# A change to a kernel

A Trainium2 kernel in raw Bass. Each change is traced through the code before it is run; then its result is given, and at the end why.

## The inputs

The reference program's inputs, by name, type and shape:

~~~text
x: float32 [16, 256, 128]
ctx_512: float32 [16, 64, 64]
g_xattn: float32 [2]
g_ffn: float32 [2]
L0_xattn_Wk: float32 [128, 128]
L0_xattn_bk: float32 [128]
L0_xattn_Wq: float32 [128, 128]
L0_xattn_bq: float32 [128]
L0_xattn_Wv: float32 [128, 128]
L0_xattn_bv: float32 [128]
L0_xattn_Wck: float32 [64, 128]
L0_xattn_bck: float32 [128]
L0_xattn_Wcq: float32 [128, 128]
L0_xattn_bcq: float32 [128]
L0_xattn_Wcv: float32 [64, 128]
L0_xattn_bcv: float32 [128]
L0_xattn_Wp: float32 [128, 128]
L0_xattn_bp: float32 [128]
L0_ffn_W_fc: float32 [512, 128]
L0_ffn_b_fc: float32 [512]
L0_ffn_A_fc: float32 [16, 128]
L0_ffn_B_fc: float32 [512, 16]
L0_ffn_W_proj: float32 [128, 512]
L0_ffn_b_proj: float32 [128]
L0_ffn_A_proj: float32 [16, 512]
L0_ffn_B_proj: float32 [128, 16]
L1_xattn_ln1_g: float32 [128]
L1_xattn_ln1_b: float32 [128]
L1_xattn_ln2_g: float32 [128]
L1_xattn_ln2_b: float32 [128]
L1_xattn_a1_wq: float32 [16, 128, 32]
L1_xattn_a1_wk: float32 [16, 128, 32]
L1_xattn_a1_wv: float32 [16, 128, 32]
L1_xattn_a1_li1_w: float32 [512, 128]
L1_xattn_a1_li1_b: float32 [128]
L1_xattn_a1_lnx_g: float32 [128]
L1_xattn_a1_lnx_b: float32 [128]
L1_xattn_a1_lny_g: float32 [128]
L1_xattn_a1_lny_b: float32 [128]
L1_xattn_a1_ln3_g: float32 [128]
L1_xattn_a1_ln3_b: float32 [128]
L1_xattn_a1_li2_w: float32 [128, 512]
L1_xattn_a1_li2_b: float32 [512]
L1_xattn_a1_li3_w: float32 [512, 128]
L1_xattn_a1_li3_b: float32 [128]
L1_xattn_a2_wq: float32 [16, 128, 32]
L1_xattn_a2_wk: float32 [16, 64, 32]
L1_xattn_a2_wv: float32 [16, 64, 32]
L1_xattn_a2_li1_w: float32 [512, 128]
L1_xattn_a2_li1_b: float32 [128]
L1_xattn_a2_lnx_g: float32 [128]
L1_xattn_a2_lnx_b: float32 [128]
L1_xattn_a2_lny_g: float32 [64]
L1_xattn_a2_lny_b: float32 [64]
L1_xattn_a2_ln3_g: float32 [128]
L1_xattn_a2_ln3_b: float32 [128]
L1_xattn_a2_li2_w: float32 [128, 512]
L1_xattn_a2_li2_b: float32 [512]
L1_xattn_a2_li3_w: float32 [512, 128]
L1_xattn_a2_li3_b: float32 [128]
L1_ffn_gate_w: float32 [8, 128]
L1_ffn_gate_b: float32 [8]
L1_ffn_w1: float32 [8, 512, 128]
L1_ffn_b1: float32 [8, 512]
L1_ffn_w2: float32 [8, 128, 512]
L1_ffn_b2: float32 [8, 128]
~~~

## The kernel

This version passes the check below. Parts that the changes do not touch are left out, as marked.

~~~python
from contextlib import ExitStack
import concourse.bass as bass
from concourse import mybir
P = 128
B, S, C = 16, 256, 128
TC, CC = 64, 64
H = 16
SB = S // P
UNITS = H // 2
QUADS = H // 4
EPS = 1e-5
MASKED = -1e30
EXPERTS, HID = 8, 512
W1_COLS = HID + HID // P
MT = 512
MB = MT // P
MSTEPS = B * S // MT
FC = HID // P
# ... lines 19 to 28 left out
class Count:
    def __init__(self, sem):
        self.sem, self.n = sem, 0
    def inc(self, ins, by=1):
        ins.then_inc(self.sem, by)
        self.n += by
class Step:
    def __init__(self, n, reg=None, start=0):
        self.n, self.reg, self.start = n, reg, start
# ... lines 38 to 51 left out
    def row(self, eng):
        return self.n if self.reg is None else eng.snap(self.reg * 2 + self.n)
class Signal:
    def __init__(self, sem, base):
        self.sem, self.base = sem, base
    def due(self, step, fn):
        v = step.count(fn)
        return None if v is None else v + self.base
    def at(self, step, fn):
        v = self.due(step, fn)
        assert v is not None
        return v
def apart(eng, k, step):
    if step.reg is not None:
        eng.sem_inc(k.through)
def pipeline(eng, steps, body):
    for n in range(4):
        body(Step(n))
    with eng.Fori(2, steps // 2 - 1) as i:
        body(Step(0, i, 2))
        body(Step(1, i, 2))
    body(Step(steps - 2))
    body(Step(steps - 1))
class Attention:
# ... lines 76 to 81 left out
    def __init__(self, k, name, kind, D, mask, src, base, dst, ctx, ctx_norm, w):
        self.name, self.kind, self.D, self.mask = name, kind, D, mask
        self.src, self.base, self.dst, self.ctx, self.ctx_norm = src, base, dst, ctx, ctx_norm
# ... lines 85 to 91 left out
        self.nv = 2 if kind == "self" and self.G == 4 else 1
        self.slots = self.SLOTS[(kind, self.G)]
# ... lines 94 to 100 stand in the diff
        each = dict(x_in=16, base_in=16, stored=16, stats=1, aggr=1, eps_in=1, rstd=1, wn=1, t_full=1, side=1, qk_full=G,
                    q_ready=G, km_ready=G, v_full=self.nv, v_ready=self.nv, s_full=U, max_ready=U, exp_done=U,
                    tr_full=turned, pt_ready=copied, pv_done=QUADS if kind == "self" else 2, num_saved=self.regions,
                    rden=1, rx=1, r_full=G, ot=G, y_full=1, res=1, biased=1)
        if kind == "self":
            each.update(odd_pt_ready=copied)
# ... lines 107 to 123 left out
        at = 5 if step.reg is not None else step.n
        return [(kind, i, step + (b - at)) for (v, kind, i, b) in self.pieces(at) if v == u]
    def before(self, step, u, kind, i):
        at = 5 if step.reg is not None else step.n
# ... lines 128 to 154 left out
def sync_attention(sp, a):
    k, s = a.k, a.s
    def load_x(b):
        row = b.row(sp)
        if (due := s["x_in"].due(b, lambda t: 16 * t)) is not None:
            sp.wait_ge(s["x_in"].sem, due)
            apart(sp, k, b)
        if (due := s["wn"].due(b, lambda t: t - 1)) is not None:
            sp.wait_ge(s["wn"].sem, due)
            apart(sp, k, b)
        sp.dma_start(k.x_in[:, b.parity], a.src[row].rearrange("(k p) c -> p k c", p=P)).then_inc(s["x_in"].sem, 16)
# ... lines 166 to 175 left out
                    sp.wait_ge(s["t_full"].sem, due)
                    apart(sp, k, b)
            sp.dma_start(k.ctx_in[:, b.parity], a.ctx[row]).then_inc(s["ctx_in"].sem, 16)
    def load_base(b):
        row = b.row(sp)
        if (due := s["base_in"].due(b, lambda t: 16 * t)) is not None:
            sp.wait_ge(s["base_in"].sem, due)
# ... lines 183 to 186 left out
        sp.dma_start(k.base_in[:, b.parity], a.base[row].rearrange("(k p) c -> p k c", p=P)).then_inc(s["base_in"].sem, 16)
    def store(b):
        row = b.row(sp)
# ... lines 190 to 197 left out
    def body(t):
        if t.n < B - 2 or t.reg is not None:
            load_x(t + 2)
        load_base(t)
        if t.reg is None and t.n < 4:
            for dst, src in a.weights_ahead[t.n::4]:
                sp.dma_start(dst, src).then_inc(a.loaded_ahead, 16)
        if t.n > 0 or t.reg is not None:
            store(t + -1)
# ... lines 207 to 209 left out
def tensor_attention(pe, a):
    k, s, w = a.k, a.s, a.w
    def piece(t, u, kind, i, b):
# ... lines 213 to 218 left out
        if kind == "T":
# ... lines 220 to 223 left out
            pe.wait_ge(s["wn"].sem, s["wn"].at(b, lambda x: x + 1))
            for blk in range(SB):
                last = pe.transpose(bank[:, blk * P:(blk + 1) * P], k.wn[:, b.parity, blk], k.ident[:, :])
            if a.kind == "cross":
                src = k.cn if a.ctx_norm else k.ctx_in
                last = pe.transpose(bank[0:CC, 256:256 + TC], src[:, b.parity], k.ident[0:TC, 0:TC])
            last.then_inc(s["t_full"].sem, 1)
# ... lines 231 to 299 left out
    def self_values(b, q):
# ... lines 301 to 304 left out
        reg = q if r > 1 else 0
# ... lines 306 to 325 left out
        half, blk = c // 2, c % 2
# ... lines 327 to 371 left out
        last = t.reg is None and t.n == B - 1
# ... lines 373 to 433 left out
        act.mul(k.km[:, b.parity, h], k.kT[:, a.keys_at(b, a.group(v))], w["own"][:, h % a.HG:h % a.HG + 1]).then_inc(s["odd_km_ready"].sem, 1)
# ... lines 435 to 475 left out
        last = t.reg is None and t.n == B - 1
# ... lines 477 to 499 left out
def vector_norm_stats(dve, k, s, x, stats, aggr, names, b, blocks):
    for blk in range(blocks):
        last = dve.bn_stats(stats[:, blk], x[:, blk])
    last.then_inc(s[names[0]].sem, 1)
    dve.wait_ge(s[names[0]].sem, s[names[0]].at(b, lambda t: t + 1))
    apart(dve, k, b)
    for blk in range(blocks):
        last = dve.bn_aggr(aggr[:, blk], stats[:, blk])
    last.then_inc(s[names[1]].sem, 1)
def vector_attention(dve, a):
    k, s, w = a.k, a.s, a.w
    def norm_stats(b):
        dve.wait_ge(s["x_in"].sem, s["x_in"].at(b, lambda t: 16 * (t + 1)))
# ... lines 513 to 517 left out
    def norm(b):
        dve.wait_ge(s["rstd"].sem, s["rstd"].at(b, lambda t: t + 1))
        if (due := s["t_full"].due(b, lambda t: t - 1)) is not None:
            dve.wait_ge(s["t_full"].sem, due)
        for blk in range(SB):
            last = dve.tensor_scalar(k.wn[:, b.parity, blk], k.x_in[:, b.parity, blk], k.aggr[:, b.parity, blk, 0:1],
                                     k.rstd[:, b.parity, blk:blk + 1], ALU.subtract, ALU.mult)
        last.then_inc(s["wn"].sem, 1)
        if a.ctx_norm:
            dve.wait_ge(s["crstd"].sem, s["crstd"].at(b, lambda t: t + 1))
            dve.tensor_scalar(k.cn[:, b.parity], k.ctx_in[:, b.parity], k.caggr[:, b.parity, 0, 0:1],
                              k.crstd[:, b.parity, 0:1], ALU.subtract, ALU.mult).then_inc(s["cn"].sem, 1)
    def piece(kind, i, b):
        bank = a.bank(kind, i)
        if kind == "T":
            dve.wait_ge(s["t_full"].sem, s["t_full"].at(b, lambda x: x + 1))
# ... lines 534 to 550 left out
        if kind == "Q":
# ... lines 552 to 571 left out
            own = w["own"][:, :].unsqueeze(2).to_broadcast([P, n, TC])
# ... lines 573 to 608 left out
            dve.wait_ge(s["biased"].sem, s["biased"].at(b, lambda x: x + 1))
# ... lines 610 to 613 left out
    def own_keys(b, v):
# ... lines 615 to 618 left out
        own = w["own"][:, h % a.HG:h % a.HG + 1]
# ... lines 620 to 657 left out
        for blk in range(SB):
# ... lines 659 to 701 left out
def gpsimd_attention(pool, a):
    k, s, w = a.k, a.s, a.w
    def rstd(b):
        pool.wait_ge(s["aggr"].sem, s["aggr"].at(b, lambda t: t + 1))
        if (due := s["wn"].due(b, lambda t: t - 1)) is not None:
            pool.wait_ge(s["wn"].sem, due)
        pool.tensor_tensor(k.vareps[:, b.parity], k.aggr[:, b.parity, :, 1], k.eps[0:k.vareps.shape[0], 0:k.vareps.shape[2]], ALU.add).then_inc(s["eps_in"].sem, 1)
        pool.wait_ge(s["eps_in"].sem, s["eps_in"].at(b, lambda t: t + 1))
        pool.tensor_tensor(k.rstd[:, b.parity], k.vareps[:, b.parity], k.minus_half[:, 0:SB], ALU.pow).then_inc(s["rstd"].sem, 1)
        if a.ctx_norm:
# ... lines 712 to 714 left out
            pool.tensor_tensor(k.cvareps[:, b.parity], k.caggr[:, b.parity, :, 1], k.eps[0:k.cvareps.shape[0], 0:k.cvareps.shape[2]], ALU.add).then_inc(s["ceps"].sem, 1)
# ... lines 716 to 718 left out
    def bias(b):
        pool.wait_ge(s["base_in"].sem, s["base_in"].at(b, lambda t: 16 * (t + 1)))
        if (due := s["res"].due(b, lambda t: t - 1)) is not None:
            pool.wait_ge(s["res"].sem, due)
        pool.tensor_tensor(k.base_sum[:, b.parity], k.base_in[:, b.parity],
                           w["o_bias"].unsqueeze(1).to_broadcast([P, SB, C]), ALU.add).then_inc(s["biased"].sem, 1)
    def mask(b, u):
        pool.wait_ge(s["exp_done"].sem, s["exp_done"].at(b, lambda x: UNITS * x + u + 1))
        apart(pool, k, b)
        for n in range(2):
            blocks = k.probs[:, u % 2, n].rearrange("p (q t) -> p q t", t=P)[:, 0:4:3]
            last = pool.affine_select(out=blocks, in_=blocks, compare_op=ALU.is_ge, fill=0.0, base=-1,
                                      pattern=[[0, 2], [1, P]], channel_multiplier=-1)
        last.then_inc(s["masked"].sem, 1)
# ... lines 733 to 738 stand in the diff
    def body(t):
        n = a.nslots
        bias(t)
        for u in range(n):
            if a.mask == "after" and (u + 2 < n or exists(t, 1)):
                mask(t if u + 2 < n else t + 1, u + 2 if u + 2 < n else u + 2 - n)
            if u == n - 2 and exists(t, 2):
                rstd(t + 2)
    pipeline(pool, B, body)
class Mlp:
    def __init__(self, k, name, src, also, after, dst, keep, start, w):
        self.k, self.name, self.src, self.also, self.after = k, name, src, also, after
        self.dst, self.keep, self.start, self.w = dst, keep, start, w
        each = dict(x_in=16, stored=16, stats=1, aggr=1, eps_in=1, rstd=1, wn=1, t_full=1, xt=1, h_full=FC, gelu=FC,
# ... lines 753 to 758 stand in the diff
            each.update(both=1, also_in=16)
        if start is not None:
            each.update(start_in=16)
        self.s = k.signals(each, MSTEPS)
def mlp_rows(x, row):
    return x.rearrange("(m n) s c -> m (n s) c", n=MT // S)[row].rearrange("(k p) c -> p k c", p=P)
def sync_mlp(sp, m):
    k, s = m.k, m.s
    def load(t):
        row = t.row(sp)
        if (due := s["x_in"].due(t, lambda x: 16 * x)) is not None:
            sp.wait_ge(s["x_in"].sem, due)
            apart(sp, k, t)
        if (due := s["biased"].due(t, lambda x: x - 1)) is not None:
            sp.wait_ge(s["biased"].sem, due)
            apart(sp, k, t)
        if (due := s["wn"].due(t, lambda x: x - 1)) is not None:
            sp.wait_ge(s["wn"].sem, due)
            apart(sp, k, t)
        sp.dma_start(k.mx[:, t.parity], mlp_rows(m.src, row)).then_inc(s["x_in"].sem, 16)
# ... lines 779 to 783 left out
    def load_start(t):
        row = t.row(sp)
# ... lines 786 to 792 left out
    def store(t):
        row = t.row(sp)
# ... lines 795 to 809 left out
    def body(t):
        if m.start is not None:
            load_start(t)
        if t.reg is not None or t.n + 2 < MSTEPS:
            load(t + 2)
        if t.reg is not None or t.n > 0:
            store(t + -1)
    pipeline(sp, MSTEPS, body)
    store(Step(MSTEPS - 1))
    if m.keep is not None:
        sp.wait_ge(s["kept"].sem, s["kept"].base + 16 * MSTEPS)
    sp.wait_ge(s["stored"].sem, s["stored"].base + 16 * MSTEPS)
def tensor_mlp(pe, m):
    k, s, w = m.k, m.s, m.w
    def turn(t):
        pe.wait_ge(s["wn"].sem, s["wn"].at(t, lambda x: x + 1))
        if (due := s["xt"].due(t, lambda x: x)) is not None:
            pe.wait_ge(s["xt"].sem, due)
        for blk in range(MB):
            last = pe.transpose(k.misc[:, blk * P:(blk + 1) * P], k.mwn[:, t.parity, blk], k.ident[:, :])
        last.then_inc(s["t_full"].sem, 1)
    def body(t):
        pe.wait_ge(s["xt"].sem, s["xt"].at(t, lambda x: x + 1))
        for f in range(FC):
            if (due := s["gelu"].due(t, lambda x: FC * (x - 1) + f + 1)) is not None:
                pe.wait_ge(s["gelu"].sem, due)
            pe.matmul(k.scores[f // 2][:, (f % 2) * 512:(f % 2 + 1) * 512], w["w1"][:, f * P:(f + 1) * P], k.mxt[:, t.parity],
# ... lines 837 to 842 stand in the diff
            for f in range(FC):
                if blk == 0:
                    pe.wait_ge(s["gelu"].sem, s["gelu"].at(t, lambda x: FC * x + f + 1))
# ... lines 846 to 853 stand in the diff
        if (due := s["y_full"].due(t, lambda x: x - 1)) is not None:
            act.wait_ge(s["y_full"].sem, due)
        for f in range(FC):
# ... lines 857 to 863 stand in the diff
        dve.wait_ge(s["x_in"].sem, s["x_in"].at(t, lambda x: 16 * (x + 1)))
        vector_norm_stats(dve, k, s, k.mx[:, t.parity], k.mstats[:, t.parity], k.maggr[:, t.parity], ("stats", "aggr"), t, MB)
    def norm(t):
        dve.wait_ge(s["rstd"].sem, s["rstd"].at(t, lambda x: x + 1))
        if (due := s["t_full"].due(t, lambda x: x - 1)) is not None:
            dve.wait_ge(s["t_full"].sem, due)
        for blk in range(MB):
            last = dve.tensor_scalar(k.mwn[:, t.parity, blk], k.mx[:, t.parity, blk], k.maggr[:, t.parity, blk, 0:1],
                                     k.mrstd[:, t.parity, blk:blk + 1], ALU.subtract, ALU.mult)
        last.then_inc(s["wn"].sem, 1)
    def gain(t):
        dve.wait_ge(s["t_full"].sem, s["t_full"].at(t, lambda x: x + 1))
# ... lines 876 to 881 left out
        last.then_inc(s["xt"].sem, 1)
    def finish(t):
        dve.wait_ge(s["y_full"].sem, s["y_full"].at(t, lambda x: x + 1))
        dve.wait_ge(s["biased"].sem, s["biased"].at(t, lambda x: x + 1))
# ... lines 886 to 888 left out
        if m.after == "norm":
            if (due := s["rn"].due(t, lambda x: x - 1)) is not None:
                dve.wait_ge(s["rn"].sem, due)
# ... lines 892 to 897 stand in the diff
        if m.after == "norm":
            vector_norm_stats(dve, k, s, k.mr[:, t.parity], k.mrstats[:, t.parity], k.mraggr[:, t.parity],
                              ("rstats", "raggr"), t, MB)
        else:
            dve.wait_ge(s["start_in"].sem, s["start_in"].at(t, lambda x: 16 * (x + 1)))
            if (due := s["stored"].due(t, lambda x: 16 * (x - 1))) is not None:
                dve.wait_ge(s["stored"].sem, due)
            dve.scalar_tensor_tensor(out=k.mout[:, t.parity].rearrange("p k c -> p (k c)"),
# ... lines 906 to 917 stand in the diff
        norm_stats(Step(b))
        norm(Step(b))
    gain(Step(0))
    def body(t):
        if t.reg is not None or t.n + 1 < MSTEPS:
            gain(t + 1)
        if t.reg is not None or t.n + 2 < MSTEPS:
# ... lines 925 to 936 stand in the diff
        pool.wait_ge(s[names[0]].sem, s[names[0]].at(t, lambda x: x + 1))
        if (due := s[names[3]].due(t, lambda x: x - 1)) is not None:
            pool.wait_ge(s[names[3]].sem, due)
        pool.tensor_tensor(eps[:, t.parity], aggr[:, t.parity, :, 1], k.eps[:, 0:MB], ALU.add).then_inc(s[names[1]].sem, 1)
        pool.wait_ge(s[names[1]].sem, s[names[1]].at(t, lambda x: x + 1))
        pool.tensor_tensor(out[:, t.parity], eps[:, t.parity], k.minus_half[:, 0:MB], ALU.pow).then_inc(s[names[2]].sem, 1)
    def rstd(t):
        power(k.maggr, k.meps, k.mrstd, ("aggr", "eps_in", "rstd", "wn"), t)
    def bias(t):
        pool.wait_ge(s["x_in"].sem, s["x_in"].at(t, lambda x: 16 * (x + 1)))
# ... lines 947 to 949 left out
        if m.also is not None:
            pool.wait_ge(s["also_in"].sem, s["also_in"].at(t, lambda x: 16 * (x + 1)))
            pool.tensor_tensor(k.mboth[:, t.parity], x, k.malso[:, t.parity], ALU.add).then_inc(s["both"].sem, 1)
            pool.wait_ge(s["both"].sem, s["both"].at(t, lambda x: x + 1))
            x = k.mboth[:, t.parity]
        pool.tensor_tensor(k.msum[:, t.parity], x, w["bias"].unsqueeze(1).to_broadcast([P, MB, C]), ALU.add)\
            .then_inc(s["biased"].sem, 1)
    def after(t):
        power(k.mraggr, k.mreps, k.mrrstd, ("raggr", "reps", "rrstd", "rn"), t)
    def gains(t):
        pool.wait_ge(s["rn"].sem, s["rn"].at(t, lambda x: x + 1))
        if (due := s["out"].due(t, lambda x: x - 1)) is not None:
            pool.wait_ge(s["out"].sem, due)
        if (due := s["stored"].due(t, lambda x: 16 * (x - 1))) is not None:
            pool.wait_ge(s["stored"].sem, due)
        pool.tensor_tensor(k.mrg[:, t.parity], k.mrn[:, t.parity], w["out_gain"].unsqueeze(1).to_broadcast([P, MB, C]),
                           ALU.mult).then_inc(s["gained"].sem, 1)
        pool.wait_ge(s["gained"].sem, s["gained"].at(t, lambda x: x + 1))
        pool.tensor_tensor(k.mout[:, t.parity], k.mrg[:, t.parity], w["out_shift"].unsqueeze(1).to_broadcast([P, MB, C]),
                           ALU.add).then_inc(s["out"].sem, 1)
    rstd(Step(0))
    rstd(Step(1))
    bias(Step(0))
    def body(t):
        if t.reg is not None or t.n + 1 < MSTEPS:
# ... lines 975 to 1083 stand in the diff
        self.chosen, self.counted, self.placed, self.scattered = (k.sem(n) for n in ("chosen", "counted", "placed", "scattered"))
def tensor_sort(pe, m):
    k = m.k
    pe.wait_ge(m.chosen, 5)
    pe.matmul(k.num[:, 0:256], k.up_to[:, :], k.chosen, start=True, stop=True)
    pe.matmul(k.num[:, 256:512], k.ones[:, :], k.chosen, start=True, stop=True).then_inc(m.counted, 1)
def vector_sort(dve, m):
# ... lines 1091 to 1096 left out
    logits = blocks(k.logits.rearrange("p a n -> p (a n)"))
# ... lines 1098 to 1138 left out
def gpsimd_sort(pool, m):
    k = m.k
    rows = k.rows.rearrange("p a n -> p (a n)")
    pool.wait_ge(m.placed, PLACED)
    for j in range(BLOCKS):
        pool.indirect_dma_start(m.places, bass.IndirectOffsetOnAxis(ap=k.place[:, j:j + 1], axis=0), rows[:, j * P:(j + 1) * P], None)\
            .then_inc(m.scattered, 16)
    pool.wait_ge(m.scattered, 16 * BLOCKS)
class Tiles:
    def __init__(self, k, src, dst, w):
        self.k, self.src, self.dst, self.w = k, src, dst, w
        self.s = k.signals(dict(x_in=16, stored=16, t_full=1, xt=1, w1_in=2, h_full=2, relu_scalar=2, relu_vector=2, y_full=1, out=1), PAIRS)
def sync_tiles(sp, m):
    k, s = m.k, m.s
    def load(t):
        row = t.row(sp)
        if (due := s["x_in"].due(t, lambda x: 16 * x)) is not None:
            sp.wait_ge(s["x_in"].sem, due)
            apart(sp, k, t)
        if (due := s["t_full"].due(t, lambda x: x - 1)) is not None:
            sp.wait_ge(s["t_full"].sem, due)
            apart(sp, k, t)
        sp.dma_start(k.tx[:, t.parity], m.src.rearrange("(t n p) c -> t p n c", n=2, p=P)[row]).then_inc(s["x_in"].sem, 16)
    def store(t):
        row = t.row(sp)
# ... lines 1164 to 1171 left out
    def body(t):
        if t.reg is not None or t.n + 2 < PAIRS:
            load(t + 2)
        if t.reg is not None or t.n > 0:
            store(t + -1)
# ... lines 1177 to 1187 left out
        pe.wait_ge(s["x_in"].sem, s["x_in"].at(t, lambda x: 16 * (x + 1)))
        if (due := s["xt"].due(t, lambda x: x)) is not None:
            pe.wait_ge(s["xt"].sem, due)
        for n in range(2):
            last = pe.transpose(k.misc[:, n * P:(n + 1) * P], k.tx[:, t.parity, n], k.ident[:, :])
        last.then_inc(s["t_full"].sem, 1)
# ... lines 1194 to 1196 left out
        pe.wait_ge(s["xt"].sem, s["xt"].at(t, lambda x: x + 1))
# ... lines 1198 to 1203 left out
        at = pe.snap(expert_of(pe, k, t, n) * HID)
# ... lines 1205 to 1217 left out
    def body(t):
        for n in range(2):
            if t.reg is not None or t.n + 1 < PAIRS:
                hidden(t + 1, n)
            outs(t, n)
            if n == 0 and (t.reg is not None or t.n + 2 < PAIRS):
                turn(t + 2)
    pipeline(pe, PAIRS, body)
def scalar_tiles(act, m):
    k, s, w = m.k, m.s, m.w
    def weights(t, n):
        at = act.snap(expert_of(act, k, t, n) * W1_COLS)
# ... lines 1230 to 1236 left out
    def body(t):
        more = t.reg is not None or t.n + 2 < PAIRS
# ... lines 1239 to 1250 left out
def vector_tiles(dve, m):
    k, s, w = m.k, m.s, m.w
    def turned(t):
        dve.wait_ge(s["t_full"].sem, s["t_full"].at(t, lambda x: x + 1))
        if (due := s["h_full"].due(t, lambda x: 2 * (x - 1))) is not None:
            dve.wait_ge(s["h_full"].sem, due)
        dve.tensor_copy(k.txt[:, t.parity], k.misc[:, 0:2 * P]).then_inc(s["xt"].sem, 1)
# ... lines 1258 to 1264 left out
        at = [dve.snap(expert_of(dve, k, t, n) * C) for n in range(2)]
# ... lines 1266 to 1274 left out
    def body(t):
        relu(t, 0)
        relu(t, 1)
        if t.reg is not None or t.n + 2 < PAIRS:
            turned(t + 2)
        finish(t)
    pipeline(dve, PAIRS, body)
class Gather:
    def __init__(self, k, rows, src, dst, w):
        self.k, self.rows, self.src, self.dst, self.w = k, rows, src, dst, w
        self.s = k.signals(dict(x_in=16, even_rows_in=8 * MB, odd_rows_in=8 * MB, stored=16, out=1), MSTEPS)
def sync_gather(sp, m):
    k, s = m.k, m.s
    def load(t):
        row = t.row(sp)
        if (due := s["x_in"].due(t, lambda x: 16 * x)) is not None:
            sp.wait_ge(s["x_in"].sem, due)
            apart(sp, k, t)
        if (due := s["out"].due(t, lambda x: x - 1)) is not None:
            sp.wait_ge(s["out"].sem, due)
            apart(sp, k, t)
        sp.dma_start(k.mx[:, t.parity], mlp_rows(m.src, row)).then_inc(s["x_in"].sem, 16)
    def store(t):
        row = t.row(sp)
# ... lines 1299 to 1306 left out
    def body(t):
        store(t)
        if t.reg is not None or t.n + 2 < MSTEPS:
            load(t + 2)
# ... lines 1311 to 1317 left out
        for blk in range(MB):
# ... lines 1319 to 1323 left out
    def body(t):
        flat = lambda x: x.rearrange("p k c -> p (k c)")
        dve.wait_ge(s["x_in"].sem, s["x_in"].at(t, lambda x: 16 * (x + 1)))
        rows_in = s["odd_rows_in" if t.parity else "even_rows_in"]
        dve.wait_ge(rows_in.sem, rows_in.at(t, lambda x: 16 * MB * (x // 2 + 1)))
        if (due := s["stored"].due(t, lambda x: 16 * (x - 1))) is not None:
            dve.wait_ge(s["stored"].sem, due)
        dve.scalar_tensor_tensor(out=flat(k.mout[:, t.parity]), in0=flat(k.my[:, t.parity]), scalar=m.w["gate"],
                                 in1=flat(k.mx[:, t.parity]), op0=ALU.mult, op1=ALU.add).then_inc(s["out"].sem, 1)
    pipeline(dve, MSTEPS, body)
class Core:
# ... lines 1335 to 1338 left out
        self.num = ctx.enter_context(nc.psum_tensor("num", [P, 512], F32))
        self.misc = ctx.enter_context(nc.psum_tensor("misc", [P, 512], F32))
        self.ident = self.sb("ident", [P, P])
        self.identb = self.sb("identb", [P, P], BF16)
        self.above = self.sb("above", [P, P], BF16)
        self.own8 = self.sb("own8", [P, 16])
        self.own32 = self.sb("own32", [P, 4])
        self.own_columns = self.sb("own_columns", [P, 4, 32])
        self.own_pair8 = self.sb("own_pair8", [P, 8, P])
        self.own_pair32 = self.sb("own_pair32", [P, 8, P])
        self.minus_half = self.sb("minus_half", [P, 4])
        self.eps = self.sb("eps", [P, 4])
        self.falling = self.sb("falling", [P, EXPERTS])
        self.ones = self.sb("ones", [P, P])
        self.zeros = self.sb("zeros", [P, 512])
        self.up_to = self.sb("up_to", [P, P])
# ... lines 1355 to 1358 left out
        self.at = 0
        t = self.take
        self.through = self.sem("through")
# ... lines 1362 to 1364 left out
        self.xq, self.xk, self.wn, self.x_in = t(2, 256), t(2, 256), t(2, 2, 128), t(2, 2, 128)
        self.base_in, self.base_sum, self.res = t(2, 2, 128), t(2, 2, 128), t(2, 2, 128)
        self.kT = t(4, 256)
        self.nmax, self.sums, self.rsum = t(2, 4), t(2, 2, 16), t(2, 2, 16)
        self.stats, self.aggr, self.vareps, self.rstd = t(2, 2, 6), t(2, 2, 2), t(2, 2), t(2, 2)
# ... lines 1370 to 1372 left out
        self.at = 0
# ... lines 1374 to 1377 left out
        self.at = 0
        self.mx, self.malso, self.mstart, self.mwn = t(2, 4, 128), t(2, 4, 128), t(2, 4, 128), t(2, 4, 128)
        self.mxt, self.msum, self.mboth, self.mr = t(2, 512), t(2, 4, 128), t(2, 4, 128), t(2, 4, 128)
# ... lines 1381 to 1404 left out
    def sb(self, name, shape, dt=F32):
        return self.ctx.enter_context(self.nc.sbuf_tensor(name, shape, dt))
    def sem(self, name):
        return self.ctx.enter_context(self.nc.semaphore(name))
    def signals(self, each, steps):
        out = {}
        for name, n in each.items():
            if name not in self.counts:
                self.counts[name] = (self.sem(name), 0)
            sem, base = self.counts[name]
            out[name] = Signal(sem, base)
            self.counts[name] = (sem, base + n * steps)
        return out
# ... lines 1418 to 1428 left out
class Weights:
    FIRST_ROWS = ("bk", "bq", "bck", "bcq", "bv", "bcv")
    LATER_ROWS = tuple(f"{a}_{n}" for a in ("a1", "a2") for n in ("lnx_g", "lnx_b", "lny_g", "lny_b", "ln3_g", "ln3_b"))
    def __init__(self, k):
# ... lines 1433 to 1469 left out
def first_loads(w, g_xattn, g_ffn, A):
    rows = [(w.first_rows[i:i + 1, :], A[n].rearrange("(a n) -> a n", a=1)) for i, n in enumerate(w.FIRST_ROWS)]
# ... lines 1472 to 1498 left out
class Ready:
    FILLED_FIRST, RESULTS_FIRST = 2, 5
    def __init__(self, k):
        self.made, self.loaded_first, self.loaded_later = k.sem("made"), k.sem("loaded_first"), k.sem("loaded_later")
        self.gated, self.filled, self.result = k.sem("gated"), k.sem("filled"), k.sem("result")
        self.turned, self.emptied = k.sem("turned"), k.sem("emptied")
# ... lines 1505 to 1526 left out
class Prepare:
    ROW_MAX, MAX, DIAGONAL, SCALE, INVERSE, QUANTISED = 1, 2, 3, 4, 5, 15
    def __init__(self, k, w, r, later):
        self.k, self.w, self.r, self.later = k, w, r, later
def nothing(eng, m):
# ... lines 1532 to 1583 left out
def vector_prepare(dve, m):
# ... lines 1585 to 1624 left out
    dve.tensor_tensor(w.fc[:, :], k.num[:, :], k.fc_t, ALU.add)
    dve.wait_ge(r.filled, filled + 6)
    result.inc(dve.tensor_tensor(k.proj_sum, k.misc[:, :], k.proj_t, ALU.add))
# ... lines 1628 to 1657 stand in the diff
        keep(k.own_pair8[part], [[16, 8], [-1, P]], 8 * half + 7, 0)
        for j in range(2):
# ... lines 1660 to 1673 stand in the diff
        sorted_in, sorted_out = (nc.dram_tensor(n, [TILES * P, C], F32, kind="Internal").ap() for n in ("sorted_in", "sorted_out"))
        later += [(sorted_in.rearrange("(t p n) c -> t p (n c)", p=P, n=4)[i], k.zeros[:, :]) for i in range(TILES // 4)]
# ... lines 1676 to 1684 left out
        def mlp(a, i):
            t = w.attn[a]
            return dict(gain=w.col(a + "_ln3_g"), shift=w.col(a + "_ln3_b"), w1=t["li2_w"], b1=w.hidden_bias(i), w2=t["li3_w"],
                        bias=t["li3_b"][:, :], out_gain=w.ln["ln2_g"][:, :], out_shift=w.ln["ln2_b"][:, :], gate=w.gates[:, 1:2])
        parts = [
# ... lines 1690 to 1693 left out
            Prepare(k, w, r, 16 * len(later)),
            Mlp(k, "c", s2, None, "norm", xx, x2, None, dict(
                gain=None, shift=None, w1=w.fc, b1=w.hidden_bias(0), w2=w.proj, bias=w.proj_bg[:, :],
                out_gain=w.ln["ln1_g"][:, :], out_shift=w.ln["ln1_b"][:, :])),
# ... lines 1698 to 1705 stand in the diff
            Gather(k, sorted_out, x3, out, dict(gate=w.gates[:, 3:4])),
        ][0:parts_run]
        [p for p in parts if not isinstance(p, Prepare)][-1].dst = out
        parts[0].weights_ahead, parts[0].loaded_ahead = later, r.loaded_later
        block = stack.enter_context(nc.Block())
        def phases(eng, programs):
            for n, part in enumerate(parts):
                eng.drain().then_inc(phase, 1)
                eng.wait_ge(phase, 5 * (n + 1))
                programs[type(part)](eng, part)
        @block.sync
        def _(sp):
# ... lines 1718 to 1750 stand in the diff
    import concourse.bacc as bacc
    from concourse.bass_utils import run_bass_kernel_spmd
# ... lines 1753 to 1765 left out
~~~

## The check

Each version is built for the chip and then run in the instruction-level simulator with its race detector on. The run must end, and the outputs must be finite and agree with the reference within bounds. A version can fail by a data race, a semaphore race, a deadlock, NaN or inf, wrong values, a read of memory that it has not written, or a refusal by the build. The simulator fills memory that was never written with NaN and refuses most reads of bytes that still belong to an earlier tile.

## Change 1, to the kernel above

~~~diff
--- before.py
+++ after.py
@@ -94,7 +94,7 @@
         self.nslots = len(self.slots)
         self.regions = QUADS if self.G == 4 else 1
         self.k = k
-        self.weights_ahead, self.loaded_ahead = [], None
+        self.weights_ahead, self.loaded_ahead, self.constants_ahead = [], None, None
         U, G = (UNITS, self.G) if kind == "self" else (4, self.G)
         turned = H if kind == "self" else 4
         copied = H // 2 if kind == "self" else 4
@@ -733,6 +733,8 @@
     exists = lambda t, ahead: t.reg is not None or t.n + ahead < B
     rstd(Step(0))
     rstd(Step(1))
+    if a.constants_ahead is not None:
+        a.constants_ahead(pool)
     if a.mask == "after":
         for u in range(2):
             mask(Step(0), u)
@@ -753,6 +755,8 @@
                     y_full=1, biased=1, r=1, out=1)
         if after == "norm":
             each.update(rstats=1, raggr=1, reps=1, rrstd=1, rn=1, gained=1)
+        if after == "route":
+            each.update(rstats=1, raggr=1, reps=1, rrstd=1, rn=1, rt_full=1, rxt=1, g_full=1, logits=1, rows_kept=1)
         if keep is not None:
             each.update(kept=16)
         if also is not None:
@@ -837,6 +841,8 @@
                       start=True, stop=True).then_inc(s["h_full"].sem, 1)
         if t.reg is not None or t.n + 1 < MSTEPS:
             turn(t + 1)
+        if m.after == "route" and (t.reg is not None or t.n > 1):
+            route_logits(t + -2)
         if (due := s["r"].due(t, lambda x: x - 1)) is not None:
             pe.wait_ge(s["r"].sem, due)
         for blk in range(MB):
@@ -846,8 +852,26 @@
                 last = pe.matmul(k.turned[t.parity][:, blk * P:(blk + 1) * P], k.mh[:, t.parity, f, blk * P:(blk + 1) * P],
                                  w["w2"][:, f], start=(f == 0), stop=(f == FC - 1))
         last.then_inc(s["y_full"].sem, 1)
+        if m.after == "route" and (t.reg is not None or t.n > 0):
+            route_turn(t + -1)
+    def route_turn(t):
+        pe.wait_ge(s["rn"].sem, s["rn"].at(t, lambda x: x + 1))
+        if (due := s["logits"].due(t, lambda x: x)) is not None:
+            pe.wait_ge(s["logits"].sem, due)
+        for blk in range(MB):
+            last = pe.transpose(k.num[:, blk * P:(blk + 1) * P], k.mrn[:, t.parity, blk], k.ident[:, :])
+        last.then_inc(s["rt_full"].sem, 1)
+    def route_logits(t):
+        pe.wait_ge(s["rxt"].sem, s["rxt"].at(t, lambda x: x + 1))
+        for blk in range(MB):
+            last = pe.matmul(k.num[:, blk * EXPERTS:(blk + 1) * EXPERTS], k.mrg[:, t.parity, blk], w["gate_w"], start=True, stop=True)
+        last.then_inc(s["g_full"].sem, 1)
     turn(Step(0))
     pipeline(pe, MSTEPS, body)
+    if m.after == "route":
+        route_logits(Step(MSTEPS - 2))
+        route_turn(Step(MSTEPS - 1))
+        route_logits(Step(MSTEPS - 1))
 def scalar_mlp(act, m):
     k, s, w = m.k, m.s, m.w
     def body(t):
@@ -857,7 +881,16 @@
             act.wait_ge(s["h_full"].sem, s["h_full"].at(t, lambda x: FC * x + f + 1))
             act.activation(k.mh[:, t.parity, f], k.scores[f // 2][:, (f % 2) * 512:(f % 2 + 1) * 512], ACT.Gelu,
                            bias=w["b1"][:, f:f + 1], scale=1.0).then_inc(s["gelu"].sem, 1)
+        if m.after == "route" and (t.reg is not None or t.n > 0):
+            keep_rows(t + -1)
+    def keep_rows(t):
+        row = t.row(act)
+        act.wait_ge(s["rn"].sem, s["rn"].at(t, lambda x: x + 1))
+        act.copy(k.rows[:, bass.ds(row, 1)].rearrange("p a n -> p (a n)"), k.mrn[:, t.parity].rearrange("p k c -> p (k c)"))\
+           .then_inc(s["rows_kept"].sem, 1)
     pipeline(act, MSTEPS, body)
+    if m.after == "route":
+        keep_rows(Step(MSTEPS - 1))
 def vector_mlp(dve, m):
     k, s, w = m.k, m.s, m.w
     def norm_stats(t):
@@ -892,6 +925,8 @@
         else:
             if (due := s["out"].due(t, lambda x: x - 1)) is not None:
                 dve.wait_ge(s["out"].sem, due)
+            if (due := s["rn"].due(t, lambda x: x - 1)) is not None:
+                dve.wait_ge(s["rn"].sem, due)
         dve.tensor_tensor(k.mr[:, t.parity].rearrange("p k c -> p (k c)"), k.turned[t.parity][:, :],
                           k.msum[:, t.parity].rearrange("p k c -> p (k c)"), ALU.add).then_inc(s["r"].sem, 1)
         dve.wait_ge(s["r"].sem, s["r"].at(t, lambda x: x + 1))
@@ -906,12 +941,17 @@
                                      in0=k.mr[:, t.parity].rearrange("p k c -> p (k c)"), scalar=w["gate"],
                                      in1=k.mstart[:, t.parity].rearrange("p k c -> p (k c)"), op0=ALU.mult, op1=ALU.add)\
                .then_inc(s["out"].sem, 1)
+            dve.wait_ge(s["out"].sem, s["out"].at(t, lambda x: x + 1))
+            vector_norm_stats(dve, k, s, k.mout[:, t.parity], k.mrstats[:, t.parity], k.mraggr[:, t.parity],
+                              ("rstats", "raggr"), t, MB)
     def normed(t):
         dve.wait_ge(s["rrstd"].sem, s["rrstd"].at(t, lambda x: x + 1))
-        if (due := s["gained"].due(t, lambda x: x - 1)) is not None:
-            dve.wait_ge(s["gained"].sem, due)
+        for name in ("gained",) if m.after == "norm" else ("rt_full", "rows_kept"):
+            if (due := s[name].due(t, lambda x: x - 1)) is not None:
+                dve.wait_ge(s[name].sem, due)
+        src = k.mr if m.after == "norm" else k.mout
         for blk in range(MB):
-            last = dve.tensor_scalar(k.mrn[:, t.parity, blk], k.mr[:, t.parity, blk], k.mraggr[:, t.parity, blk, 0:1],
+            last = dve.tensor_scalar(k.mrn[:, t.parity, blk], src[:, t.parity, blk], k.mraggr[:, t.parity, blk, 0:1],
                                      k.mrrstd[:, t.parity, blk:blk + 1], ALU.subtract, ALU.mult)
         last.then_inc(s["rn"].sem, 1)
     for b in range(2):
@@ -925,12 +965,31 @@
             norm_stats(t + 2)
         if t.reg is not None or t.n + 2 < MSTEPS:
             norm(t + 2)
-        if m.after == "norm" and (t.reg is not None or t.n > 0):
+        if m.after == "route" and (t.reg is not None or t.n > 1):
+            route_logits(t + -2)
+        if t.reg is not None or t.n > 0:
             normed(t + -1)
         finish(t)
+        if m.after == "route" and (t.reg is not None or t.n > 0):
+            route_turned(t + -1)
+    def route_turned(t):
+        dve.wait_ge(s["rt_full"].sem, s["rt_full"].at(t, lambda x: x + 1))
+        if (due := s["g_full"].due(t, lambda x: x - 1)) is not None:
+            dve.wait_ge(s["g_full"].sem, due)
+        dve.tensor_copy(k.mrg[:, t.parity].rearrange("p k c -> p (k c)"), k.num[:, :]).then_inc(s["rxt"].sem, 1)
+    def route_logits(t):
+        row = t.row(dve)
+        dve.wait_ge(s["g_full"].sem, s["g_full"].at(t, lambda x: x + 1))
+        dve.tensor_tensor(k.logits[:, bass.ds(row, 1)].rearrange("p a n -> p (a n)").rearrange("p (k e) -> p k e", e=EXPERTS),
+                          k.num[:, 0:MB * EXPERTS].rearrange("p (k e) -> p k e", e=EXPERTS),
+                          w["gate_b"].unsqueeze(1).to_broadcast([P, MB, EXPERTS]), ALU.add).then_inc(s["logits"].sem, 1)
     pipeline(dve, MSTEPS, body)
-    if m.after == "norm":
-        normed(Step(MSTEPS - 1))
+    if m.after == "route":
+        route_logits(Step(MSTEPS - 2))
+    normed(Step(MSTEPS - 1))
+    if m.after == "route":
+        route_turned(Step(MSTEPS - 1))
+        route_logits(Step(MSTEPS - 1))
 def gpsimd_mlp(pool, m):
     k, s, w = m.k, m.s, m.w
     def power(aggr, eps, out, names, t):
@@ -975,109 +1034,15 @@
             bias(t + 1)
         if t.reg is not None or t.n + 2 < MSTEPS:
             rstd(t + 2)
-        if m.after == "norm":
-            after(t)
-            if t.reg is not None or t.n > 0:
-                gains(t + -1)
+        after(t)
+        if m.after == "norm" and (t.reg is not None or t.n > 0):
+            gains(t + -1)
     pipeline(pool, MSTEPS, body)
     if m.after == "norm":
         gains(Step(MSTEPS - 1))
 TILES = B * S // P + EXPERTS
 PAIRS = TILES // 2
 BLOCKS = B * S // P
-class Route:
-    def __init__(self, k, src, w):
-        self.k, self.src, self.w = k, src, w
-        self.s = k.signals(dict(x_in=16, stats=1, aggr=1, eps_in=1, rstd=1, wn=1, t_full=1, xt=1, g_full=1, logits=1,
-                                rows_kept=1), MSTEPS)
-def sync_route(sp, m):
-    k, s = m.k, m.s
-    def load(t):
-        row = t.row(sp)
-        if (due := s["x_in"].due(t, lambda x: 16 * x)) is not None:
-            sp.wait_ge(s["x_in"].sem, due)
-            apart(sp, k, t)
-        if (due := s["wn"].due(t, lambda x: x - 1)) is not None:
-            sp.wait_ge(s["wn"].sem, due)
-            apart(sp, k, t)
-        sp.dma_start(k.mx[:, t.parity], mlp_rows(m.src, row)).then_inc(s["x_in"].sem, 16)
-    load(Step(0))
-    load(Step(1))
-    def body(t):
-        if t.reg is not None or t.n + 2 < MSTEPS:
-            load(t + 2)
-    pipeline(sp, MSTEPS, body)
-def tensor_route(pe, m):
-    k, s, w = m.k, m.s, m.w
-    def body(t):
-        pe.wait_ge(s["wn"].sem, s["wn"].at(t, lambda x: x + 1))
-        if (due := s["xt"].due(t, lambda x: x)) is not None:
-            pe.wait_ge(s["xt"].sem, due)
-        for blk in range(MB):
-            last = pe.transpose(k.misc[:, blk * P:(blk + 1) * P], k.mwn[:, t.parity, blk], k.ident[:, :])
-        last.then_inc(s["t_full"].sem, 1)
-        pe.wait_ge(s["xt"].sem, s["xt"].at(t, lambda x: x + 1))
-        if (due := s["logits"].due(t, lambda x: x)) is not None:
-            pe.wait_ge(s["logits"].sem, due)
-        for blk in range(MB):
-            last = pe.matmul(k.num[:, blk * EXPERTS:(blk + 1) * EXPERTS], k.mxt[:, t.parity, blk * P:(blk + 1) * P],
-                             w["gate_w"], start=True, stop=True)
-        last.then_inc(s["g_full"].sem, 1)
-    pipeline(pe, MSTEPS, body)
-def scalar_route(act, m):
-    k, s = m.k, m.s
-    def body(t):
-        row = t.row(act)
-        act.wait_ge(s["wn"].sem, s["wn"].at(t, lambda x: x + 1))
-        act.copy(k.rows[:, bass.ds(row, 1)].rearrange("p a n -> p (a n)"), k.mwn[:, t.parity].rearrange("p k c -> p (k c)"))\
-           .then_inc(s["rows_kept"].sem, 1)
-    pipeline(act, MSTEPS, body)
-def vector_route(dve, m):
-    k, s, w = m.k, m.s, m.w
-    def stats(t):
-        dve.wait_ge(s["x_in"].sem, s["x_in"].at(t, lambda x: 16 * (x + 1)))
-        vector_norm_stats(dve, k, s, k.mx[:, t.parity], k.mstats[:, t.parity], k.maggr[:, t.parity], ("stats", "aggr"), t, MB)
-    def norm(t):
-        dve.wait_ge(s["rstd"].sem, s["rstd"].at(t, lambda x: x + 1))
-        if (due := s["t_full"].due(t, lambda x: x - 1)) is not None:
-            dve.wait_ge(s["t_full"].sem, due)
-        if (due := s["rows_kept"].due(t, lambda x: x - 1)) is not None:
-            dve.wait_ge(s["rows_kept"].sem, due)
-        for blk in range(MB):
-            last = dve.tensor_scalar(k.mwn[:, t.parity, blk], k.mx[:, t.parity, blk], k.maggr[:, t.parity, blk, 0:1],
-                                     k.mrstd[:, t.parity, blk:blk + 1], ALU.subtract, ALU.mult)
-        last.then_inc(s["wn"].sem, 1)
-    for n in range(2):
-        stats(Step(n))
-        norm(Step(n))
-    def body(t):
-        row = t.row(dve)
-        more = t.reg is not None or t.n + 2 < MSTEPS
-        if more:
-            stats(t + 2)
-        dve.wait_ge(s["t_full"].sem, s["t_full"].at(t, lambda x: x + 1))
-        if (due := s["g_full"].due(t, lambda x: x - 1)) is not None:
-            dve.wait_ge(s["g_full"].sem, due)
-        dve.tensor_copy(k.mxt[:, t.parity], k.misc[:, :]).then_inc(s["xt"].sem, 1)
-        if more:
-            norm(t + 2)
-        dve.wait_ge(s["g_full"].sem, s["g_full"].at(t, lambda x: x + 1))
-        dve.tensor_tensor(k.logits[:, bass.ds(row, 1)].rearrange("p a n -> p (a n)").rearrange("p (k e) -> p k e", e=EXPERTS),
-                          k.num[:, 0:MB * EXPERTS].rearrange("p (k e) -> p k e", e=EXPERTS),
-                          w["gate_b"].unsqueeze(1).to_broadcast([P, MB, EXPERTS]), ALU.add).then_inc(s["logits"].sem, 1)
-    pipeline(dve, MSTEPS, body)
-def gpsimd_route(pool, m):
-    k, s = m.k, m.s
-    def body(t):
-        pool.wait_ge(s["aggr"].sem, s["aggr"].at(t, lambda x: x + 1))
-        if (due := s["wn"].due(t, lambda x: x - 1)) is not None:
-            pool.wait_ge(s["wn"].sem, due)
-        pool.tensor_tensor(k.meps[:, t.parity], k.maggr[:, t.parity, :, 1], k.eps[:, 0:MB], ALU.add)\
-            .then_inc(s["eps_in"].sem, 1)
-        pool.wait_ge(s["eps_in"].sem, s["eps_in"].at(t, lambda x: x + 1))
-        pool.tensor_tensor(k.mrstd[:, t.parity], k.meps[:, t.parity], k.minus_half[:, 0:MB], ALU.pow)\
-            .then_inc(s["rstd"].sem, 1)
-    pipeline(pool, MSTEPS, body)
 class Sort:
     def __init__(self, k, places):
         self.k, self.places = k, places
@@ -1628,30 +1593,32 @@
     dve.wait_ge(r.result, result.n)
     dve.tensor_scalar(raws[1], k.proj_sum, w.gates[:, 2:3], None, ALU.mult)
     result.inc(dve.tensor_scalar(w.proj_bg[:, :], w.proj_b[:, :], w.gates[:, 2:3], None, ALU.mult))
-def gpsimd_constants(pool, k, w, made):
-    def fill(t, v):
-        made.inc(pool.memset(t, v))
-    def keep(t, pattern, base, cm, op=ALU.is_ge, v=0.0):
-        pool.wait_ge(made.sem, made.n)
-        made.inc(pool.affine_select(out=t, in_=t, compare_op=op, fill=v, base=base, pattern=pattern, channel_multiplier=cm))
+def gpsimd_constants(pool, k, made):
+    fill, keep = makers(pool, made)
     fill(k.ident[:, :], 0.0)
     keep(k.ident[:, :], [[-1, P]], 0, 1, ALU.not_equal, 1.0)
-    for t, v in ((k.identb, 0.0), (k.above, 0.0), (k.own8, 1.0), (k.own32, 1.0), (k.ones, 1.0), (k.up_to, 1.0), (k.zeros, 0.0), (k.minus_half, -0.5), (k.eps, EPS)):
+    for t, v in ((k.identb, 0.0), (k.above, 0.0), (k.own8, 1.0), (k.ones, 1.0), (k.minus_half, -0.5), (k.eps, EPS), (k.zeros, 0.0)):
         fill(t[:, :], v)
-    for t in (k.own_columns, k.own_pair8, k.own_pair32):
+    fill(k.own_columns[:, :, :], 1.0)
+    keep(k.identb[:, :], [[-1, P]], 0, 1, ALU.not_equal, 1.0)
+    keep(k.above[:, :], [[-1, P]], 0, 1, ALU.is_ge, MASKED)
+    own_heads(keep, k.own8, 8)
+    keep(k.own_columns[:, :, :], [[-8, 4], [1, 32]], 0, 0)
+    keep(k.own_columns[:, :, :], [[8, 4], [-1, 32]], 7, 0)
+    assert made.n == CONSTANTS, made.n
+CONSTANTS = 16
+def gpsimd_later_constants(pool, k, made):
+    fill, keep = makers(pool, made)
+    fill(k.own32[:, :], 1.0)
+    fill(k.up_to[:, :], 1.0)
+    for t in (k.own_pair8, k.own_pair32):
         fill(t[:, :, :], 1.0)
     for e in range(EXPERTS):
         fill(k.falling[:, e:e + 1], float(EXPERTS - e))
     for tile in range(TILES):
         fill(k.tile_numbers[:, tile:tile + 1], float(tile))
     keep(k.up_to[:, :], [[1, P]], 0, -1)
-    keep(k.identb[:, :], [[-1, P]], 0, 1, ALU.not_equal, 1.0)
-    keep(k.above[:, :], [[-1, P]], 0, 1, ALU.is_ge, MASKED)
-    for own, n in ((k.own8, 8), (k.own32, 32)):
-        keep(own[:, :], [[-n, P // n]], 0, 1)
-        keep(own[:, :], [[n, P // n]], n - 1, -1)
-    keep(k.own_columns[:, :, :], [[-8, 4], [1, 32]], 0, 0)
-    keep(k.own_columns[:, :, :], [[8, 4], [-1, 32]], 7, 0)
+    own_heads(keep, k.own32, 32)
     for half in range(2):
         part = slice(64 * half, 64 * half + 64)
         keep(k.own_pair8[part], [[-16, 8], [1, P]], -8 * half, 0)
@@ -1660,14 +1627,23 @@
             four = k.own_pair32[part].rearrange("p (g j) c -> p g j c", j=2)[:, :, j]
             keep(four, [[0, 4], [1, P]], -(64 * j + 32 * half), 0)
             keep(four, [[0, 4], [-1, P]], 64 * j + 32 * half + 31, 0)
+    pool.wait_ge(made.sem, made.n)
+def makers(pool, made):
+    def fill(t, v):
+        made.inc(pool.memset(t, v))
+    def keep(t, pattern, base, cm, op=ALU.is_ge, v=0.0):
+        pool.wait_ge(made.sem, made.n)
+        made.inc(pool.affine_select(out=t, in_=t, compare_op=op, fill=v, base=base, pattern=pattern, channel_multiplier=cm))
+    return fill, keep
+def own_heads(keep, own, n):
+    keep(own[:, :], [[-n, P // n]], 0, 1)
+    keep(own[:, :], [[n, P // n]], n - 1, -1)
 def network(nc, x, ctx_512, g_xattn, g_ffn, A, F, X, M, out, parts_run=None):
     with ExitStack() as stack:
         k = Core(nc, stack)
         w, r = Weights(k), Ready(k)
-        made = Count(r.made)
         first, later = first_loads(w, g_xattn, g_ffn, A), later_loads(w, F, X, M)
         phase, cleared = k.sem("phase"), k.sem("cleared")
-        made_all = 43 + TILES
         def dram(name):
             return nc.dram_tensor(name, [B, S, C], F32, kind="Internal").ap()
         s1, s2, x2, xx, xo1, xm, xo2, x3 = (dram(n) for n in ("s1", "s2", "x2", "xx", "xo1", "xm", "xo2", "x3"))
@@ -1698,8 +1674,7 @@
             Attention(k, "d", "self", 32, "after", xx, xx, xo1, None, False, second("a1")),
             Mlp(k, "e", xo1, xx, "norm", xm, None, None, mlp("a1", 1)),
             Attention(k, "f", "cross", 32, None, xm, xm, xo2, ctx_512, True, second("a2")),
-            Mlp(k, "g", xo2, xm, "add", x3, None, x2, mlp("a2", 2)),
-            Route(k, x3, dict(gate_w=w.gate_w[:, :], gate_b=w.gate_b[:, :])),
+            Mlp(k, "g", xo2, xm, "route", x3, None, x2, dict(mlp("a2", 2), gate_w=w.gate_w[:, :], gate_b=w.gate_b[:, :])),
             Sort(k, sorted_in),
             Tiles(k, sorted_in, sorted_out, dict(w1=w.w1[:, :, :].rearrange("p e n -> p (e n)"),
                                                  w2=w.w2[:, :, :, :].rearrange("p e f c -> p (e f c)"), b2=w.b2)),
@@ -1718,33 +1693,34 @@
             sp.wait_ge(cleared, 1)
             for dst, src in first:
                 sp.dma_start(dst, src).then_inc(r.loaded_first, 16)
-            phases(sp, {Attention: sync_attention, Mlp: sync_mlp, Route: sync_route, Sort: nothing, Tiles: sync_tiles, Gather: sync_gather, Prepare: nothing})
+            phases(sp, {Attention: sync_attention, Mlp: sync_mlp, Sort: nothing, Tiles: sync_tiles, Gather: sync_gather, Prepare: nothing})
         @block.gpsimd
         def _(pool):
-            gpsimd_constants(pool, k, w, made)
-            assert made.n == made_all, made.n
-            pool.wait_ge(r.made, made_all)
-            phases(pool, {Attention: gpsimd_attention, Mlp: gpsimd_mlp, Route: gpsimd_route, Sort: gpsimd_sort, Tiles: nothing, Gather: gpsimd_gather, Prepare: nothing})
+            made = Count(r.made)
+            gpsimd_constants(pool, k, made)
+            pool.wait_ge(r.made, CONSTANTS)
+            parts[0].constants_ahead = lambda pool: gpsimd_later_constants(pool, k, made)
+            phases(pool, {Attention: gpsimd_attention, Mlp: gpsimd_mlp, Sort: gpsimd_sort, Tiles: nothing, Gather: gpsimd_gather, Prepare: nothing})
         @block.scalar
         def _(act):
             act.wait_ge(cleared, 1)
             act.wait_ge(r.loaded_first, 16 * len(first))
             act.activation(w.gates[:, :], w.raw_gates[:, :], ACT.Tanh).then_inc(r.gated, 1)
-            phases(act, {Attention: scalar_attention, Mlp: scalar_mlp, Route: scalar_route, Sort: nothing, Tiles: scalar_tiles, Gather: nothing, Prepare: scalar_prepare})
+            phases(act, {Attention: scalar_attention, Mlp: scalar_mlp, Sort: nothing, Tiles: scalar_tiles, Gather: nothing, Prepare: scalar_prepare})
         @block.tensor
         def _(pe):
             pe.wait_ge(r.loaded_first, 16 * len(first))
-            pe.wait_ge(r.made, made_all)
+            pe.wait_ge(r.made, CONSTANTS)
             tensor_first(pe, k, w, r)
-            phases(pe, {Attention: tensor_attention, Mlp: tensor_mlp, Route: tensor_route, Sort: tensor_sort, Tiles: tensor_tiles, Gather: nothing, Prepare: tensor_prepare})
+            phases(pe, {Attention: tensor_attention, Mlp: tensor_mlp, Sort: tensor_sort, Tiles: tensor_tiles, Gather: nothing, Prepare: tensor_prepare})
         @block.vector
         def _(dve):
             dve.memset(w.first_rows[:, :], 0.0)
             dve.memset(w.later_rows[:, :], 0.0).then_inc(cleared, 1)
             dve.wait_ge(r.loaded_first, 16 * len(first))
-            dve.wait_ge(r.made, made_all)
+            dve.wait_ge(r.made, CONSTANTS)
             vector_first(dve, k, w, r)
-            phases(dve, {Attention: vector_attention, Mlp: vector_mlp, Route: vector_route, Sort: vector_sort, Tiles: vector_tiles, Gather: vector_gather, Prepare: vector_prepare})
+            phases(dve, {Attention: vector_attention, Mlp: vector_mlp, Sort: vector_sort, Tiles: vector_tiles, Gather: vector_gather, Prepare: vector_prepare})
 OUT = (B, S, C)
 def kernel(**inputs):
     import numpy as np
~~~

### Trace

1. The hunks, in order.
- `Attention.__init__`: a new field `constants_ahead`.
- `gpsimd_attention`: calls it after `rstd(Step(1))`.
- `Mlp` signals: "route" adds rstats, raggr, reps, rrstd, rn, rt_full, rxt, g_full, logits and rows_kept.
- `tensor_mlp`: `route_turn` (mrn to bank `num`) and `route_logits` (mrg to `num[:, 0:32]`).
- `scalar_mlp`: `keep_rows` (mrn to rows).
- `vector_mlp`: an rn wait in `finish`, statistics of `mout`, a generalised `normed`, plus `route_turned` and `route_logits`.
- `gpsimd_mlp`: `after(t)` on every step. The class `Route` and its five programs go.
- Constants: split into 16 first ones and the rest. `made` moves into the GpSimd block, and the waits use `CONSTANTS`.
- Parts: g becomes "route" and `Route` leaves the list.

2. Count of the first constants. ident fill and keep give 2; seven fills give 9; the own_columns fill gives 10; identb and above keeps give 12; own_heads on own8 gives 14; two own_columns keeps give 16. The assert holds. The later ones: own32 and up_to 2, two pairs 2, falling 8, tile_numbers 40, up_to keep 1, own32 keeps 2, own_pair8 4, own_pair32 2·2·2 = 8, in all 67. 16 + 67 = 83 = 43 + 40, so nothing is dropped.

3. Can another increment meet `pe.wait_ge(r.made, CONSTANTS)`? Later increments come only after GpSimd passes `eng.wait_ge(phase, 5 * (n + 1))` with value 5, which needs all five engines' drains. PE and DVE issue those after their wait for 16. The semaphore is ordered.

4. Is a late constant read too early? `minus_half`, `eps`, `ident`, `identb`, `above`, `own8`, `ones` and `zeros` are in the first 16. `zeros` feeds the `later` DMAs issued inside part 0, after the barrier. `up_to` is read in `tensor_sort`. own32 has 32-row heads, and D=32 starts at part d. The own_pair masks split the partitions at 64, matching two heads of TC = 64 context keys stacked, which is cross attention, hence not the first part if that is self attention. The reading lines and the first two entries of `parts` are left out, so this is only supported by shape. The later set ends with `pool.wait_ge(made.sem, made.n)` and the phase drain follows, so part 1 onward is ordered.

5. GpSimd cores across affine_selects: the Trainium skill (GPSIMD engine) warns that consecutive Pool instructions are no barrier between cores. Each `keep` waits for `made.n`, all that was issued before it, so the fills it reads have landed.

6. Route operands. `route_turn` transposes mrn block [128,128] fp32 into `num[:, blk*P:...]`, 512 fp32 in all, exactly one 2 KiB bank. `route_turned` copies it to mrg[:, parity], 4·128 = 512 elements. `route_logits` uses mrg[:, parity, blk] as [c, row] and gate_w as [c, 8], giving [row, 8] at columns 8·blk. Every matmul is a closed group with start and stop, so clearing the bank's bits hurts no open sum (skill page on PSUM). DVE reads one PSUM operand and PE writes PSUM only: legal. GpSimd's `after` touches only the m statistics.

7. Trips on bank `num`. Step t=0: nothing from route. t=1: PE does y(1), then route_turn(0), which waits rn ≥ 1 with no logits due. DVE does normed(0), finish(1), route_turned(0) after rt_full ≥ 1. t=2: PE route_logits(0) waits rxt ≥ 1, DVE route_logits(0) waits g_full ≥ 1, normed(1) and finish(2) follow, and PE route_turn(1) waits logits ≥ 1 before overwriting the bank. So turn, copy, logits matmul, add and next turn form a closed chain and no two engines share the bank.

8. Does this chain deadlock against the MLP chain at t=4? DVE gain(5) needs PE turn(5), which precedes PE route_logits(2). That one needs rxt 3, made at the end of DVE body(3) after rt_full 3, made at the end of PE body(3). DVE route_logits(2) then gets g_full 3. normed(3) needs rrstd 4, from GpSimd after(3), which needs raggr 4 from finish(3): already done. GpSimd rstd(6) sits after after(3) and before after(4), so norm(6) is served. finish(4) needs y_full 5, and PE y(4) needs gelu(4), which ACT issues before keep_rows(3). keep_rows(3) needs rn 4, issued by normed(3) without any need of ACT's current body: its rows_kept due is for step 1. No cycle.

9. Last trips. PE body(7) holds route_logits(5) and route_turn(6); the tail is logits(6), turn(7), logits(7). DVE body(7) holds logits(5), normed(6), finish(7), turned(6); the tail is logits(6), normed(7), turned(7), logits(7). turn(7) waits rn 8 and logits 7, both earlier in the DVE tail. ACT's tail is keep_rows(7). Each signal fires 8 times, matching `base + n * steps`.

10. Does `mout` survive its new readers? At step t, `finish` waits rn for t-2 before writing, so normed(t-2) is complete, and bn_stats(t-2) precedes it through raggr and rrstd. The store is covered by `stored` at 16(t-1). The fresh read after the scalar_tensor_tensor is preceded by `dve.wait_ge(s["out"].sem, ...)`. The skill's page on VectorE says the drain does not protect such a read, and this wait does.

11. mrn: normed(t) waits rt_full and rows_kept at t-1, so PE's and ACT's reads of t-2 are complete. mrg: route_turned waits g_full at t-1. mraggr and mrstats at t: the rn wait for t-2 covers both GpSimd's read, through rrstd, and normed's. mrrstd and mreps: `power` waits rn at t-1. `mr` is read by the t-2 scalar_tensor_tensor, and the out due covers that. For "norm" parts `normed` keeps the gained wait and `src = k.mr`, unchanged.

12. Register steps: `t + -2` in the loop starts at 2·2-2 = 2, and `row` becomes `reg*2 - 2`, within 2..3 for i = 2. parity and `count` are in left-out lines, but negative offsets already serve `store(t + -1)`, and -2 has the parity of 0. Waits ahead of bn_aggr still carry `apart`; the wait on out ahead of bn_stats has the form of x_in ahead of bn_stats.

13. Values: Route normalised x3 read back without gain. mout is what is stored to x3, so the mean, variance, rows and logits agree. x3 is still stored for Gather, and the end of `sync_mlp` waits for all stores.

14. Do rows (8 × 512 fp32 = 16 KiB) or logits overlap a buffer now live in part g, such as mh, mrg or mout? Route left those idle, so this aliasing would be new. The allocation lines are left out, and nothing printed shows an overlap. Two semaphore names are new, rt_full and rxt, and `gate_w` arrives in g's dict with loads finished long before.

15. Weighing. No printed line gives a fault. The riskiest new access is route_turn overwriting bank `num` while DVE may still read the logits, closed by `pe.wait_ge(s["logits"].sem, due)`. Next come the overwrites of `mout`, closed by the new rn wait in `finish`. What remains is the unseen placement of rows and logits and the first use of the own_pair masks. The forecast is a pass.

Verdict before the run: it passes the check (chance of passing: 84 in 100).

### Result

The version passed the check.

## Why change 1 passed

A near version failed with a data race:

~~~text
RaceCondition: Serialization hazard (Pool instruction with Q7 core 0 reading SBUF partitions 64-79 then Pool instruction with Q7 core 4 reading SBUF partitions 64-79): the earlier instruction is Pool instruction #92 and engine Pool is only synchronized with Pool instructions through #91 when the current instruction issues; two Q7 cores both reading, or both writing, the same 16 SBUF partitions at the same time can corrupt data and hang the Pool engine (seen on trn2 hardware). Make the Pool engine wait for the earlier instruction's completion before it issues the current one.
Earlier instruction:
[cut]
~~~

From that version to this one:

~~~diff
--- before.py
+++ after.py
@@ -1628,4 +1628,5 @@
             keep(four, [[0, 4], [1, P]], -(64 * j + 32 * half), 0)
             keep(four, [[0, 4], [-1, P]], 64 * j + 32 * half + 31, 0)
+    pool.wait_ge(made.sem, made.n)
 def makers(pool, made):
     def fill(t, v):
~~~

The easiest place to break is the boundary after the moved constants. The last `keep` in `gpsimd_later_constants` works on `k.own_pair32[part]` with `part` starting at partition 64. Cores are counted from an operand's start partition, so core 0 reads partitions 64-79 there. `constants_ahead(pool)` runs inside part 0. The next Pool compute instruction, in `mask` or `bias`, spans 128 partitions, so its core 4 reads 64-79.

The rule comes from the message: two Q7 cores must not read the same 16 partitions at once, and Pool must wait for the earlier instruction's completion. Each `keep` waits for `made.n` before issuing, but the last one's own increment is awaited only by `pool.wait_ge(made.sem, made.n)`.

The near version lacks only that line. Its message gives core 0 then core 4 on 64-79, with Pool synchronized only through #91 while the earlier instruction is #92. That pair is likely the last `keep` and the first full-width instruction after it; the cut message does not name them. A wait on `exp_done` or `base_in` does not order that `keep`. Before the change, `pool.wait_ge(r.made, made_all)` gave the protection. The route chain is held separately by its waits on `logits`, `rn`, `g_full` and `rows_kept`.

On a chip. No chip run of this version is shown, and a pass in the simulator leaves that open.

The trace in hindsight. The forecast was right, but the trace missed the main hazard. Step 4 named the deciding `pool.wait_ge(made.sem, made.n)` only as ordering for part 1 onward. Step 5 tested writes against later reads, not two cores reading the same partitions, and did not look at the instruction after the last `keep`.

The counts 16, 67 and 83 recompute. Steps 4, 12 and 14 rested on left-out lines; the pass settles for the simulator the first use of the late masks, the offset of -2 and the placement of `rows` and `logits`. Step 15 ranked the `num` bank as riskiest; no run shows that.

To carry over. When Pool set-up work is moved between other Pool instructions, check whether its last instruction starts at a partition other than the next one's, and that Pool waits for its completion before issuing the next, even if both only read.
